# A change to a kernel

A Trainium2 kernel in raw Bass. Each change is traced through the code before it is run; then its result is given, and at the end why.

## The inputs

The reference program's inputs, by name, type and shape:

~~~text
x: float32 [16, 128, 256]
ctx_2048: float32 [16, 128, 256]
mask_BxS2_bk0: bool [16, 128]
L0_ffn_router_w: float32 [256, 16]
L0_ffn_router_b: float32 [16]
L0_ffn_expert_w: float32 [256, 256]
L0_ffn_expert_b: float32 [256]
L1_ffn_w_r: float32 [256]
L1_ffn_b_r: float32 []
L1_ffn_w1: float32 [256, 1024]
L1_ffn_b1: float32 [1024]
L1_ffn_w2: float32 [1024, 256]
L1_ffn_b2: float32 [256]
~~~

## The kernel

This version passes the check below. Parts that the changes do not touch are left out, as marked.

~~~python
from contextlib import ExitStack
import concourse.bass as bass
from concourse import mybir
F32 = mybir.dt.float32
BF16 = mybir.dt.bfloat16
I32 = mybir.dt.int32
U8 = mybir.dt.uint8
ALU = mybir.AluOpType
ACT = mybir.ActivationFunctionType
AX = mybir.AxisListType
P = 128
NB = 16
D = 256
NH = 8
C = P // NH
Q = 32
NU = NB // 2
STEPS = 2 * NH
NE = 16
KE = NB * P // NE
KT = P // 2
DF = 4 * D
NF = DF // P
NG = 4
EPS = 1e-5
MASKED = -1e30
SLOTS = 3
QROWS = 6 * C
SROWS = QROWS + 2
DIGITS = 15
DIGITS_A_TURN = 5
def build_program(nc, x, ctx_2048, mask, router_w, router_b, expert_w, expert_b,
                  w_r, b_r, w1, b1, w2, b2, out):
    with ExitStack() as stack:
        def sb(name, shape, dt=F32):
            return stack.enter_context(nc.sbuf_tensor(name, shape, dt))
        def bank(name):
            return stack.enter_context(nc.psum_tensor(name, [P, 512], F32))
        def sem(name):
            return stack.enter_context(nc.semaphore(name))
        q_parts_dram = nc.dram_tensor("q_parts_dram", (NU, 3, C, NH, 2 * D), BF16, kind="Internal").ap()
        k_parts_dram = nc.dram_tensor("k_parts_dram", (NU, 3, C, NH, 2 * D), BF16, kind="Internal").ap()
        xs = sb("xs", [P, NB, D])
        ctx = sb("ctx", [P, NB, D])
        ctx_stage = sb("ctx_stage", [P, 2, D])
        x_stage = sb("x_stage", [P, 2, D])
        x_new = sb("x_new", [P, 2, D])
        x_new3 = sb("x_new3", [P, 2, D])
# ... lines 49 to 53 left out
        probs = sb("probs", [P, 4, 512])
        mv0 = sb("mv0", [P, 2, 2])
        st = sb("st", [P, 2, 6])
        var16 = sb("var16", [P, 2])
        rstd_q = sb("rstd_q", [P, 2])
        minus_half = sb("minus_half", [P, 2])
        qn = sb("qn", [P, 2, D])
        q_rest = sb("q_rest", [P, 2 * D])
        q_parts = sb("q_parts", [P, 3, 2 * D], BF16)
        k_rest = sb("k_rest", [P, 2 * D])
        k_parts = sb("k_parts", [P, 3, 2 * D], BF16)
        row_max = sb("row_max", [P, 2, 2, NH])
        neg_max = sb("neg_max", [NH, 2, 2, D], BF16)
        low = sb("low", [P, 1])
        high = sb("high", [P, 1])
        num_low = sb("num_low", [P, 2, D])
        sum_high = sb("sum_high", [P, 2, D])
# ... lines 71 to 163 left out
        pick_t_psum = t1_bank[:, 0:P // 2].bitcast(BF16)
        names = """passed kept w_ones x_loaded ctx_loaded staged parts_written stacks_loaded w_small w_big mask_loaded consts_dma
        iota_done ident_done consts_done ones_done k_high k_rest k_mid k_split q_ready q_high q_rest q_mid q_split stats_q var_q root_q
        var1 root1 values_ready even_taken div_step bn1
        scores_ready max_done scorest_ready exp_done pv_done max_t ctx_t vt_done neg_hi neg_done
# ... lines 169 to 173 left out
        s = {n: sem("s_" + n) for n in names}
        neg_loaded = [sem("s_neg_loaded0"), sem("s_neg_loaded1")]
        block = stack.enter_context(nc.Block())
        def is_first(u):
            return isinstance(u, int) and u == 0
        def is_n(u, n):
            return isinstance(u, int) and u == n
        def wait_apart(eng, semaphore, value):
            eng.wait_ge(semaphore, value)
            eng.sem_inc(s["passed"], 1)
        @block.sync
        def _(sp):
            x_rows = x.rearrange("b c n -> c b n")
            ctx_rows = ctx_2048.rearrange("b c n -> c b n")
            def load_stage(u):
                if not is_first(u):
                    sp.wait_ge(s["ctx_t"], u)
                    sp.wait_ge(s["k_split"], u)
                    sp.wait_ge(s["q_split"], u)
                sp.dma_start(ctx_stage[:, :, :], ctx_rows[:, bass.ds(2 * u, 2), :]).then_inc(s["staged"], 16)
                sp.dma_start(x_stage[:, :, :], x_rows[:, bass.ds(2 * u, 2), :]).then_inc(s["staged"], 16)
            def write_k_parts(u):
                sp.wait_ge(s["k_split"], u + 1)
                for part in range(3):
                    sp.dma_start(k_parts_dram[u, part].rearrange("d h n -> h d n"),
                                 k_parts[:, part, :]).then_inc(s["parts_written"], 16)
            def write_q_parts(u):
                sp.wait_ge(s["q_split"], u + 1)
                for part in range(3):
                    sp.dma_start(q_parts_dram[u, part].rearrange("d h n -> h d n"),
                                 q_parts[:, part, :]).then_inc(s["parts_written"], 16)
            def load_stacks(u, reused):
                slot = u % SLOTS
                wait_apart(sp, s["parts_written"], 96 * (u + 1))
                if not is_first(u):
                    wait_apart(sp, s["stacks_loaded"], 96 * u)
                if reused:
                    wait_apart(sp, s["scorest_ready"], STEPS * (u - SLOTS + 1))
                k_rows = k_parts_dram[u].rearrange("p d h n -> (p d) (h n)")
                q_rows = q_parts_dram[u].rearrange("p d h n -> p d (h n)")
                k_to = k_stack[:, slot].rearrange("p h b n -> p (h b n)")
                q_to = q_stack[:, slot].rearrange("p h b n -> p (h b n)")
                n = NH * 2 * D
                sp.dma_start(k_to[0:3 * C], k_rows).then_inc(s["stacks_loaded"], 16)
                sp.dma_start(k_to[3 * C:5 * C], k_rows[0:2 * C]).then_inc(s["stacks_loaded"], 16)
                sp.dma_start(k_to[5 * C:6 * C], k_rows[0:C]).then_inc(s["stacks_loaded"], 16)
                sp.dma_start(q_to[0:3 * C], q_rows[0:1].to_broadcast([3, C, n])).then_inc(s["stacks_loaded"], 16)
                sp.dma_start(q_to[3 * C:5 * C], q_rows[1:2].to_broadcast([2, C, n])).then_inc(s["stacks_loaded"], 16)
                sp.dma_start(q_to[5 * C:6 * C], q_rows[2]).then_inc(s["stacks_loaded"], 16)
            def load_neg_max(u, i):
                wait_apart(sp, s["neg_done"], 2 * u + i + 1)
                for part in range(2):
                    sp.dma_start(q_stack[QROWS + part:QROWS + part + 1, u % SLOTS, :, i, :],
                                 neg_max[:, i, part, :]).then_inc(neg_loaded[i], 16)
            def load_small():
                for half in range(2):
                    sp.dma_start(wr_moving[:, half, 0:D], expert_w[half * P:(half + 1) * P, :]).then_inc(s["w_small"], 16)
                    sp.dma_start(wr_moving[:, half, D:D + NE], router_w[half * P:(half + 1) * P, :]).then_inc(s["w_small"], 16)
                for dst, row in ((eb_rows[:, 0:D], expert_b), (eb_rows[:, D:D + NE], router_b),
                                 (wr_rows[:, :], w_r), (b2_rows[:, :], b2)):
                    sp.dma_start(dst, row.rearrange("(a n) -> a n", a=1).to_broadcast([P, row.shape[0]])).then_inc(s["w_small"], 16)
                sp.dma_start(br_rows[:, :], b_r.to_broadcast([P, 1])).then_inc(s["w_small"], 16)
                with nc.allow_non_contiguous_dma(reason="1024 single biases, one per partition and block"):
                    sp.dma_start(b1s[:, :], b1.rearrange("(k p) -> p k", p=P)).then_inc(s["w_big"], 16)
            load_stage(0)
            sp.dma_start(mask_u8[:, :, :], mask.rearrange("(a b) m -> a b m", a=1).to_broadcast([P, NB, P])).then_inc(s["mask_loaded"], 16)
            sp.wait_ge(s["ones_done"], 1)
            sp.dma_start(k_stack[QROWS:SROWS].rearrange("p s h b n -> p (s h) (b n)"),
                         ones_bf[:, :].unsqueeze(1).to_broadcast([2, SLOTS * NH, 2 * D])).then_inc(s["w_ones"], 16)
            write_k_parts(0)
            write_q_parts(0)
            load_stage(1)
            load_stacks(0, False)
            write_k_parts(1)
            write_q_parts(1)
            load_stage(2)
            load_stacks(1, False)
            sp.dma_start(xs[:, :, :], x_rows).then_inc(s["x_loaded"], 16)
            load_small()
            sp.dma_start(ctx[:, :, :], ctx_rows).then_inc(s["ctx_loaded"], 16)
            def unit(u, more_stage, more_parts, more_max, reused):
                load_neg_max(u, 1)
                if more_parts:
                    write_k_parts(u + 2)
                    write_q_parts(u + 2)
                    if more_stage:
                        load_stage(u + 3)
                    load_stacks(u + 2, reused)
                if more_max:
                    load_neg_max(u + 1, 0)
            unit(0, True, True, True, False)
            unit(1, True, True, True, True)
            with sp.Fori(2, NU - 3) as u:
                unit(u, True, True, True, True)
            unit(NU - 3, False, True, True, True)
            unit(NU - 2, False, False, True, True)
            unit(NU - 1, False, False, False, True)
            sp.wait_ge(s["scorest_ready"], STEPS * NU)
            sp.dma_start(w1s, w1.rearrange("(k p) f -> p k f", p=P)).then_inc(s["w_big"], 16)
            sp.dma_start(w2s, w2.rearrange("(k p) f -> p k f", p=P)).then_inc(s["w_big"], 16)
            def store(t):
                sp.wait_ge(s["f_out"], 2 * t + 2)
                sp.dma_start(out.rearrange("b t n -> t b n")[:, bass.ds(2 * t, 2), :],
                             out_rows[:, bass.ds(2 * t, 2), :]).then_inc(s["out_stored"], 16)
            with sp.Fori(0, NU) as t:
                store(t)
            sp.wait_ge(s["out_stored"], 16 * NU)
        @block.gpsimd
        def _(pool):
            pool.iota(free_i[:, :], pattern=[[1, P]], base=0, channel_multiplier=0).then_inc(s["iota_done"], 1)
            pool.wait_ge(s["iota_done"], 1)
            pool.iota(part_i[:, :], pattern=[[0, 1]], base=0, channel_multiplier=1).then_inc(s["iota_done"], 1)
            pool.wait_ge(s["ones_done"], 1)
            def rest_k(u):
                wait_apart(pool, s["k_high"], u + 1)
                pool.tensor_tensor(k_rest[:, :], ctx_stage[:, :, :].rearrange("p b n -> p (b n)"), k_parts[:, 0, :],
                                   ALU.subtract).then_inc(s["k_rest"], 1)
            def low_k(u):
                wait_apart(pool, s["k_mid"], u + 1)
                pool.tensor_tensor(k_parts[:, 2, :], k_rest[:, :], k_parts[:, 1, :], ALU.subtract).then_inc(s["k_split"], 1)
            def rest_q(u):
                wait_apart(pool, s["q_high"], u + 1)
                pool.tensor_tensor(q_rest[:, :], qn[:, :, :].rearrange("p b n -> p (b n)"), q_parts[:, 0, :],
                                   ALU.subtract).then_inc(s["q_rest"], 1)
            def low_q(u):
                wait_apart(pool, s["q_mid"], u + 1)
                pool.tensor_tensor(q_parts[:, 2, :], q_rest[:, :], q_parts[:, 1, :], ALU.subtract).then_inc(s["q_split"], 1)
            def inverse_root(dst, variance, work, factor, known, summed, ready, n):
                wait_apart(pool, s[known], n + 1)
                pool.tensor_scalar(work, variance, EPS, factor, ALU.add, ALU.mult).then_inc(s[summed], 1)
                wait_apart(pool, s[summed], n + 1)
                pool.tensor_tensor(dst, work, minus_half[:, 0:dst.shape[1]], ALU.pow).then_inc(s[ready], 1)
            def root_q(u):
                inverse_root(rstd_q[:, :], mv0[:, :, 1], var16[:, :], float(C), "stats_q", "var_q", "root_q", u)
            def root_rows(b, i):
                inverse_root(rstd[:, i:i + 1], mv[:, i, 1:2], var_eps[:, i:i + 1], 1.0, "stats1", "var1", "root1", b)
            def keep_rows(rows, b, i):
                pool.tensor_copy(xs[:, b, :], rows[:, i, :]).then_inc(s["kept"], 1)
            def fill_values(b, u, i, first):
                if not first:
                    pool.wait_ge(s["pv_done"], NH * (b - 1))
                wait_apart(pool, s["vt_done"], u + 1)
                for odd in range(2):
                    from_ = vt[:, b, :, :].rearrange("p k (q o c) -> p k q o c", q=NH // 2, o=2)[:, :, :, odd, :]
                    ins = pool.tensor_copy(values_ones[:, i, :, :, odd, odd * C:odd * C + C], from_)
                ins.then_inc(s["values_ready"], 1)
            root_q(0)
            root_q(1)
            fill_values(0, 0, 0, True)
            rest_k(2)
            root_q(2)
            def unit(u, first, parts, more_parts, last):
                if parts:
                    low_k(u + 2)
                    rest_q(u + 2)
                fill_values(2 * u + 1, u, 1, first)
                if parts:
                    low_q(u + 2)
                if not first:
                    root_rows(2 * u - 1, 1)
                    keep_rows(x_new, 2 * u - 1, 1)
                if not last:
                    fill_values(2 * u + 2, u + 1, 0, False)
                root_rows(2 * u, 0)
                keep_rows(x_new, 2 * u, 0)
                if more_parts:
                    rest_k(u + 3)
                    root_q(u + 3)
            unit(0, True, True, True, False)
            with pool.Fori(1, NU - 3) as u:
# ... lines 344 to 349 left out
            def c_roots(t):
                for i in range(2):
                    inverse_root(rstd[:, i:i + 1], mv[:, i, 1:2], var_eps[:, i:i + 1], 1.0,
                                 "c_stats", "c_var", "c_root", 2 * t + i)
# ... lines 354 to 374 left out
        def _(dve):
# ... lines 376 to 381 left out
            def link(ins):
                k[0] += 1
                ins.then_inc(s["consts_done"], 1)
                dve.wait_ge(s["consts_done"], k[0])
            dve.tensor_copy(free_f[:, :], free_i[:, :])
            link(dve.tensor_copy(part_f[:, :], part_i[:, :]))
            dve.tensor_scalar(ident[:, :], free_f[:, :], part_f[:, 0:1], None, ALU.is_equal).then_inc(s["ident_done"], 1)
            dve.wait_ge(s["ident_done"], 1)
            def stats_q(u):
                if not is_first(u):
                    dve.wait_ge(s["q_split"], u)
                dve.wait_ge(s["staged"], 32 * (u + 1))
                for i in range(2):
                    dve.bn_stats(st[:, i, :], x_stage[:, i, :]).then_inc(s["bn_q"], 1)
                wait_apart(dve, s["bn_q"], 2 * u + 2)
                dve.bn_aggr(mv0[:, 0, :], st[:, 0, :])
                dve.bn_aggr(mv0[:, 1, :], st[:, 1, :]).then_inc(s["stats_q"], 1)
            stats_q(0)
            link(dve.tensor_scalar(earlier[:, :], free_f[:, :], part_f[:, 0:1], None, ALU.is_lt))
            dve.tensor_copy(ident_bf[:, :], ident[:, :])
            link(dve.tensor_scalar(work_i[:, :], free_i[:, :], 15, None, ALU.bitwise_and))
            link(dve.tensor_scalar(work_p[:, 0:1], part_i[:, :], 15, None, ALU.bitwise_and))
            link(dve.tensor_scalar(work_p[:, 1:2], part_i[:, :], 4, None, ALU.logical_shift_right))
            dve.tensor_copy(free_lo[:, :], work_i[:, :])
            dve.tensor_copy(part_lo[:, :], work_p[:, 0:1])
            link(dve.tensor_scalar(half_i[:, :], work_p[:, 1:2], 1, None, ALU.bitwise_and))
            link(dve.tensor_copy(high[:, :], half_i[:, :]))
            dve.tensor_scalar(low[:, :], high[:, :], -1.0, 1.0, ALU.mult, ALU.add)
            link(dve.tensor_copy(part_hi[:, :], work_p[:, 1:2]))
            link(dve.tensor_scalar(work_i[:, :], free_i[:, :], 4, None, ALU.logical_shift_right))
            link(dve.tensor_copy(free_hi[:, :], work_i[:, :]))
            dve.tensor_scalar(batch_of[:, :], free_f[:, 0:NH], part_hi[:, 0:1], None, ALU.is_equal)
            link(dve.tensor_scalar(same_expert[:, :], free_lo[:, :], part_lo[:, 0:1], None, ALU.is_equal))
            link(dve.scalar_tensor_tensor(earlier_batch[:, :], free_hi[:, :], part_hi[:, 0:1], same_expert[:, :],
                                          ALU.is_gt, ALU.mult))
            n_consts = k[0]
            def maximum(step, b, h, i, first_h):
                if first_h:
                    dve.wait_ge(s["max_t"], b - 1)
                dve.wait_ge(s["scores_ready"], step + 1)
                dve.tensor_reduce(row_max[:, i, :, h], score_bank[h % 2][:, :].rearrange("p (m n) -> p m n", m=2),
                                  AX.X, ALU.max).then_inc(s["max_done"], 1)
            def neg_low(b, i):
                dve.wait_ge(s["neg_hi"], b + 1)
                dve.scalar_tensor_tensor(neg_max[:, i, 1, :], t0_bank[0:NH, 0:D], -1.0, neg_max[:, i, 0, :],
                                         ALU.mult, ALU.subtract).then_inc(s["neg_done"], 1)
            def scale_q(u):
                dve.wait_ge(s["root_q"], u + 1)
                for i in range(2):
                    ins = dve.tensor_scalar(qn[:, i, :], x_stage[:, i, :], mv0[:, i, 0:1], rstd_q[:, i:i + 1],
                                            ALU.subtract, ALU.mult)
                ins.then_inc(s["q_ready"], 1)
            def gather_parts(b, i):
                odd_heads = pv_bank[i][:, D:2 * D]
                dve.wait_ge(s["even_taken"], b + 1)
                dve.scalar_tensor_tensor(denom[:, i, :], odd_heads, low[:, 0:1], sum_high[:, i, :],
                                         ALU.mult, ALU.add).then_inc(s["div_step"], 1)
                dve.scalar_tensor_tensor(numer[:, i, :], odd_heads, high[:, 0:1], num_low[:, i, :],
                                         ALU.mult, ALU.add).then_inc(s["div_step"], 1)
            def invert(b, i):
                dve.wait_ge(s["div_step"], 5 * b + 1)
                dve.reciprocal(denom_inv[:, i, :], denom[:, i, :]).then_inc(s["div_step"], 1)
            def bring_over(b, i):
                wait_apart(dve, s["div_step"], 5 * b + 3)
                dve.stream_shuffle(out=denom_own[:, i, :], in_=denom_inv[:, i, :],
                                   mask=[(n + C) % Q for n in range(Q)]).then_inc(s["div_step"], 1)
                dve.wait_ge(s["div_step"], 5 * b + 4)
                dve.tensor_tensor(numer[:, i, :], numer[:, i, :], denom_own[:, i, :], ALU.mult).then_inc(s["div_step"], 1)
            def add_x1(b, i, first):
                dve.wait_ge(s["div_step"], 5 * b + 5)
                if is_n(b, 0):
                    dve.wait_ge(s["x_loaded"], 16)
                if not first:
                    dve.wait_ge(s["kept"], b - 1)
                dve.tensor_tensor(x_new[:, i, :], numer[:, i, :], xs[:, b, :], ALU.add).then_inc(s["x1_done"], 1)
                dve.wait_ge(s["x1_done"], b + 1)
                dve.bn_stats(st3[:, i, :], x_new[:, i, :]).then_inc(s["bn1"], 1)
                wait_apart(dve, s["bn1"], b + 1)
                dve.bn_aggr(mv[:, i, :], st3[:, i, :]).then_inc(s["stats1"], 1)
            def scale_rows(b, i, first):
                if not first:
                    dve.wait_ge(s["xn_t"], b - 1)
                dve.wait_ge(s["root1"], b + 1)
                dve.tensor_scalar(xn[:, i, :], x_new[:, i, :], mv[:, i, 0:1], rstd[:, i:i + 1],
                                  ALU.subtract, ALU.mult).then_inc(s["xn_ready"], 1)
            def take_yw(b):
                dve.wait_ge(s["yw_ready"], b + 1)
                if is_n(b, 0):
                    dve.wait_ge(s["w_small"], 16 * 9)
                dve.tensor_tensor(y[:, b, :], t1_bank[:, 0:D], eb_rows[:, 0:D], ALU.add)
                dve.tensor_tensor(logits[:, b, :], t1_bank[:, D:D + NE], eb_rows[:, D:D + NE], ALU.add).then_inc(s["yw_done"], 1)
            def unit(u, first, second, last, parts, more_parts):
                a, b = 2 * u - 1, 2 * u
                for j in range(STEPS):
                    if not last:
                        maximum(STEPS * (u + 1) + j, 2 * (u + 1) + j // NH, j % NH, j // NH, j % NH == 0)
                    if j == 1:
                        neg_low(2 * u + 1, 1)
                    if j == 1 and not first:
                        gather_parts(a, 1)
                    if j == 1 and parts:
                        scale_q(u + 2)
                    if j == 2 and not first:
                        invert(a, 1)
                    if j == 3 and not first:
                        bring_over(a, 1)
                    if j == 4 and not first:
                        add_x1(a, 1, second)
                    if j == 5 and not first:
                        take_yw(2 * u - 2)
                    if j == 6 and not first:
                        scale_rows(a, 1, second)
                    if j == 9 and not last:
                        neg_low(2 * u + 2, 0)
                    if j == 9:
                        gather_parts(b, 0)
                    if j == 10:
                        invert(b, 0)
                    if j == 11:
                        bring_over(b, 0)
                    if j == 12:
                        add_x1(b, 0, first)
                    if j == 13 and not first:
                        take_yw(a)
                    if j == 14:
                        scale_rows(b, 0, first)
                    if j == 15 and more_parts:
                        stats_q(u + 3)
            def split_first(u):
                high, middle = k_parts[:, 0, :], k_parts[:, 1, :]
                dve.wait_ge(s["k_high"], u + 1)
                dve.tensor_tensor(k_rest[:, :], ctx_stage[:, :, :].rearrange("p b n -> p (b n)"), high,
                                  ALU.subtract).then_inc(s["k_rest"], 1)
                scale_q(u)
                dve.wait_ge(s["k_mid"], u + 1)
                dve.tensor_tensor(k_parts[:, 2, :], k_rest[:, :], middle, ALU.subtract).then_inc(s["k_split"], 1)
                high, middle = q_parts[:, 0, :], q_parts[:, 1, :]
                dve.wait_ge(s["q_high"], u + 1)
                dve.tensor_tensor(q_rest[:, :], qn[:, :, :].rearrange("p b n -> p (b n)"), high,
                                  ALU.subtract).then_inc(s["q_rest"], 1)
                dve.wait_ge(s["q_mid"], u + 1)
                dve.tensor_tensor(q_parts[:, 2, :], q_rest[:, :], middle, ALU.subtract).then_inc(s["q_split"], 1)
            split_first(0)
            dve.wait_ge(s["mask_loaded"], 16)
            dve.tensor_scalar(mask_bias[:, :, :], mask_u8[0:1, :, :], -1.0, -MASKED, ALU.add, ALU.mult)
            dve.tensor_reduce(valid[:, :], mask_u8[:, :, :], AX.X, ALU.max)
            stats_q(1)
            split_first(1)
            for j in range(2):
                maximum(j, 0, j, 0, False)
            with dve.Fori(1, NH // 2) as q:
                for j in range(2):
                    dve.wait_ge(s["scores_ready"], 2 * q + j + 1)
                    dve.tensor_reduce(row_max[:, 0, :, 2 * q + j],
                                      score_bank[j][:, :].rearrange("p (m n) -> p m n", m=2),
                                      AX.X, ALU.max).then_inc(s["max_done"], 1)
            neg_low(0, 0)
            with dve.Fori(0, NH // 2) as q:
                for j in range(2):
                    dve.wait_ge(s["scores_ready"], NH + 2 * q + j + 1)
                    dve.tensor_reduce(row_max[:, 1, :, 2 * q + j],
                                      score_bank[j][:, :].rearrange("p (m n) -> p m n", m=2),
                                      AX.X, ALU.max).then_inc(s["max_done"], 1)
            stats_q(2)
            unit(0, True, False, False, True, True)
            unit(1, False, True, False, True, True)
            with dve.Fori(2, NU - 3) as u:
                unit(u, False, False, False, True, True)
            unit(NU - 3, False, False, False, True, False)
            unit(NU - 2, False, False, False, False, False)
            unit(NU - 1, False, False, True, False, False)
            gather_parts(NB - 1, 1)
            invert(NB - 1, 1)
            bring_over(NB - 1, 1)
            add_x1(NB - 1, 1, False)
            take_yw(NB - 2)
            scale_rows(NB - 1, 1, False)
            take_yw(NB - 1)
            k[0] = n_consts
            dve.wait_ge(s["yw_done"], NB)
            link(dve.tensor_reduce(lg_max[:, :], logits[:, :, :], AX.X, ALU.max))
            dve.tensor_tensor(logits[:, :, :], logits[:, :, :], lg_max[:, :].unsqueeze(2).to_broadcast([P, NB, NE]),
                              ALU.subtract).then_inc(s["sh_exp"], 1)
            dve.wait_ge(s["sh_exp"], 2)
            link(dve.tensor_reduce(lg_sum[:, :], logits[:, :, :], AX.X, ALU.add))
            link(dve.reciprocal(lg_inv[:, :], lg_sum[:, :]))
            dve.tensor_tensor(logits[:, :, :], logits[:, :, :], lg_inv[:, :].unsqueeze(2).to_broadcast([P, NB, NE]),
                              ALU.mult).then_inc(s["sh_exp"], 1)
            dve.memset(thr[:, :], 0)
            dve.memset(taken[:, :], 0)
# ... lines 572 to 579 left out
            with dve.Fori(0, DIGITS // DIGITS_A_TURN) as turn:
                for n in (turn * DIGITS_A_TURN + r for r in range(DIGITS_A_TURN)):
# ... lines 582 to 590 left out
                    dve.scalar_tensor_tensor(reached[:, :], t1_bank[:, 0:3], float(KE), trial[:, 0, :],
                                             ALU.is_ge, ALU.mult, accum_out=digit[:, :]).then_inc(s["cand_ready"], 1)
                    dve.wait_ge(s["cand_ready"], 4 * n + 3)
                    dve.tensor_copy(taken[:, :], digit[:, :]).then_inc(s["cand_ready"], 1)
# ... lines 595 to 602 left out
            for g in range(2):
                link(dve.tensor_tensor_scan(running[:, g, :], ones[:, :], equal[:, g, :], 0.0, ALU.mult, ALU.add))
            dve.tensor_copy(totals[:, :], running[:, :, P - 1]).then_inc(s["eq_counted"], 1)
            dve.wait_ge(s["gt_total"], 1)
            dve.wait_ge(s["eq_total"], 1)
            link(dve.tensor_scalar(need[:, :], t1_bank[:, 3:4], -1.0, float(KE), ALU.mult, ALU.add))
            link(dve.tensor_copy(base[:, :], t1_bank[:, 4:6]))
            link(dve.tensor_tensor(base[:, 1:2], t1_bank[:, 6:7], base[:, 1:2], ALU.add))
            for g in range(2):
                link(dve.tensor_scalar(running[:, g, :], running[:, g, :], base[:, g:g + 1], need[:, 0:1], ALU.add, ALU.is_le))
            link(dve.tensor_tensor(equal[:, :, :], equal[:, :, :], running[:, :, :], ALU.mult))
            link(dve.tensor_tensor(above[:, :, :], above[:, :, :], equal[:, :, :], ALU.add))
            dve.tensor_tensor(gated[:, :, :], above[:, :, :], st_probs[:, :, :], ALU.mult).then_inc(s["gated_ready"], 1)
            dve.wait_ge(s["gate_t"], 1)
            link(dve.tensor_copy(gate[:, :], t0_bank[:, 0:NB]))
            def c_stats(t, first):
                for i in range(2):
# ... lines 620 to 622 left out
                    else:
                        dve.wait_ge(s["c_x3"], b - 1)
                    dve.scalar_tensor_tensor(x_new[:, i, :], y[:, b, :], gate[:, bass.ds(b, 1)], xs[:, b, :],
                                             ALU.mult, ALU.add).then_inc(s["c_bn"], 1)
                for i in range(2):
                    dve.wait_ge(s["c_bn"], 4 * t + 1 + i)
# ... lines 629 to 632 left out
            def c_scale(b, i, first):
                if not first:
                    dve.wait_ge(s["c_xn_t"], b - 1)
                dve.wait_ge(s["c_root"], b + 1)
                dve.tensor_scalar(xn[:, i, :], x_new[:, i, :], mv[:, i, 0:1], rstd[:, i:i + 1],
                                  ALU.subtract, ALU.mult).then_inc(s["c_xn"], 1)
            def d_scale(b, i, first):
                if not first:
                    dve.wait_ge(s["d_gath"], b - 1)
                dve.wait_ge(s["d_root"], b + 1)
                dve.tensor_scalar(z[:, i, :], x_new3[:, i, :], mv3[:, i, 0:1], rstd3[:, i:i + 1],
                                  ALU.subtract, ALU.mult).then_inc(s["d_z"], 1)
            def c_max(b, i):
                dve.wait_ge(s["c_scores"], b + 1)
                dve.tensor_reduce(sc_max[:, i:i + 1], c_bank[i][:, 256:384], AX.X, ALU.max).then_inc(s["c_max"], 1)
                dve.wait_ge(s["c_max"], b + 1)
                dve.tensor_scalar(sc_bias[:, i:i + 1], sc_max[:, i:i + 1], -(D ** -0.5), None,
                                  ALU.mult).then_inc(s["c_bias"], 1)
            def c_add(t, first):
                for i in range(2):
                    dve.wait_ge(s["c_exp"], 2 * t + i + 1)
                    dve.reciprocal(sc_inv[:, i:i + 1], sc_sum[:, i:i + 1]).then_inc(s["c_coef"], 1)
                for i in range(2):
                    dve.wait_ge(s["c_coef"], 4 * t + 1 + i)
                    dve.tensor_tensor(sc_coef[:, i:i + 1], sc_inv[:, i:i + 1], valid[:, bass.ds(2 * t + i, 1)],
                                      ALU.mult).then_inc(s["c_coef"], 1)
                for i in range(2):
                    b = 2 * t + i
# ... lines 661 to 664 left out
                    dve.scalar_tensor_tensor(x_new3[:, i, :], c_bank[i][:, 0:D], sc_coef[:, i:i + 1], x_new[:, i, :],
                                             ALU.mult, ALU.add).then_inc(s["c_x3"], 1)
            def d_stats(b, i):
                dve.wait_ge(s["c_x3"], b + 1)
                dve.bn_stats(st3[:, i, :], x_new3[:, i, :]).then_inc(s["d_bn"], 1)
                wait_apart(dve, s["d_bn"], b + 1)
                dve.bn_aggr(mv3[:, i, :], st3[:, i, :]).then_inc(s["d_stats"], 1)
            def d_score(b, i):
                dve.wait_ge(s["d_z"], b + 1)
                dve.tensor_tensor_reduce(out=z_work[:, i, :], in0=z[:, i, :], in1=wr_rows[:, :], scale=1.0, scalar=0.0,
                                         op0=ALU.mult, op1=ALU.add, accum_out=score0[:, i:i + 1]).then_inc(s["d_dot"], 1)
                dve.wait_ge(s["d_dot"], b + 1)
                dve.tensor_tensor(score[:, i:i + 1], score0[:, i:i + 1], br_rows[:, :], ALU.add).then_inc(s["d_score"], 1)
            def d_pick(t, first):
# ... lines 679 to 683 left out
                for i in range(2):
                    dve.wait_ge(s["d_rank"], 6 * t + 1 + i)
                    dve.scalar_tensor_tensor(cmp_work[:, i, :], row[i], score[:, i:i + 1], earlier[:, :], ALU.is_equal, ALU.mult,
                                             accum_out=rank_eq[:, i:i + 1]).then_inc(s["d_rank"], 1)
                for i in range(2):
# ... lines 689 to 696 left out
            def f_take(t, first):
                if not first:
                    dve.wait_ge(s["f_sc"], 2 * t)
                dve.wait_ge(s["f_y"], t + 1)
                dve.tensor_tensor(taken_out[:, :], y_bank[:, 0:D], b2_rows[:, :], ALU.add).then_inc(s["f_taken"], 1)
            def f_add(b, i):
                dve.wait_ge(s["kept"], NB + b + 1)
                dve.wait_ge(s["f_sc"], b + 1)
                dve.tensor_tensor(out_rows[:, b, :], put_bank[i][:, 0:D], xs[:, b, :],
                                  ALU.add).then_inc(s["f_out"], 1)
            def turn(v, c, d, f, o, more_c):
# ... lines 708 to 745 left out
        def _(act):
            def exponential(t, j, first):
                act.wait_ge(s["scorest_ready"], t + 1)
                if not first:
                    act.wait_ge(s["pv_done"], t - 3)
                act.activation(probs[:, j % 4, :], scoret_bank[j % 2][:, :], ACT.Exp).then_inc(s["exp_done"], 1)
            def neg_high(b, u, i):
                act.wait_ge(s["max_t"], b + 1)
                if not is_first(u):
                    act.wait_ge(neg_loaded[i], 32 * u)
                act.mul(neg_max[:, i, 0, :], t0_bank[0:NH, 0:D], -1.0).then_inc(s["neg_hi"], 1)
            def take_vt(u):
                act.wait_ge(s["ctx_t"], u + 1)
                act.copy(vt[:, bass.ds(2 * u, 2), :, :].rearrange("p b k c -> p (b k c)"),
                         t0_bank[:, :]).then_inc(s["vt_done"], 1)
            def high_k(u):
                if not is_first(u):
                    act.wait_ge(s["parts_written"], 96 * u)
                act.wait_ge(s["staged"], 32 * (u + 1))
                act.copy(k_parts[:, 0, :], ctx_stage[:, :, :].rearrange("p b n -> p (b n)")).then_inc(s["k_high"], 1)
            def mid_k(u):
                act.wait_ge(s["k_rest"], u + 1)
                act.copy(k_parts[:, 1, :], k_rest[:, :]).then_inc(s["k_mid"], 1)
            def high_q(u):
                act.wait_ge(s["q_ready"], u + 1)
                act.copy(q_parts[:, 0, :], qn[:, :, :].rearrange("p b n -> p (b n)")).then_inc(s["q_high"], 1)
            def mid_q(u):
                act.wait_ge(s["q_rest"], u + 1)
                act.copy(q_parts[:, 1, :], q_rest[:, :]).then_inc(s["q_mid"], 1)
            def take_even(b, i, first):
                act.wait_ge(s["pv_done"], NH * (b + 1))
                if not first:
                    act.wait_ge(s["div_step"], 5 * (b - 1))
                act.mul(sum_high[:, i, :], pv_bank[i][:, 0:D], high[:, 0:1])
                act.mul(num_low[:, i, :], pv_bank[i][:, 0:D], low[:, 0:1]).then_inc(s["even_taken"], 1)
            def take_xnt(b, i, first):
                act.wait_ge(s["xn_t"], b + 1)
                if not first:
                    act.wait_ge(s["yw_ready"], b - 1)
                act.copy(xnt[:, i].rearrange("p k t -> p (k t)"), t1_bank[:, 0:D]).then_inc(s["xnt_copied"], 1)
# ... lines 786 to 797 left out
            for part in range(2):
                act.dma_start(q_stack[QROWS + part:QROWS + part + 1, 0, :, 0, :],
                              neg_max[:, 0, part, :]).then_inc(neg_loaded[0], 16)
            high_k(2)
            def unit(u, first, second, last, parts, more_parts):
                for j in range(STEPS):
                    exponential(STEPS * u + j, j, first and j < 4)
                    if j == 0 and not first:
                        take_even(2 * u - 1, 1, second)
                    if j == 0 and parts:
                        mid_k(u + 2)
                    if j == 0:
                        neg_high(2 * u + 1, u, 1)
                    if j == 2 and not first:
                        take_xnt(2 * u - 2, 0, second)
                    if j == 2 and parts:
                        high_q(u + 2)
                    if j == 4 and parts:
                        mid_q(u + 2)
                    if j == 6 and parts:
                        take_vt(u + 2)
                    if j == 8:
                        take_even(2 * u, 0, first)
                    if j == 9 and not last:
                        neg_high(2 * u + 2, u + 1, 0)
                    if j == 10 and not first:
                        take_xnt(2 * u - 1, 1, second)
                    if j == 13 and more_parts:
                        high_k(u + 3)
# ... lines 827 to 884 left out
        def _(pe):
            def scores(step, u, b_in, h, free):
                if free is not None:
                    pe.wait_ge(s["max_done"], free)
                slot = u % SLOTS
                for m in range(2):
                    ins = pe.matmul(score_bank[h % 2][:, m * D:(m + 1) * D],
                                    q_stack[0:QROWS, slot, h, b_in, m * P:(m + 1) * P],
                                    k_stack[0:QROWS, slot, h, b_in, :], start=True, stop=True)
                ins.then_inc(s["scores_ready"], 1)
            def scores_t(t, u, j, free):
                b_in, h = j // NH, j % NH
                if free:
                    pe.wait_ge(s["exp_done"], t - 1)
                if h == 0:
                    pe.wait_ge(neg_loaded[b_in], 32 * (u + 1))
                slot = u % SLOTS
                for k in range(2):
                    ins = pe.matmul(scoret_bank[j % 2][:, k * D:(k + 1) * D],
                                    k_stack[0:SROWS, slot, h, b_in, k * P:(k + 1) * P],
                                    q_stack[0:SROWS, slot, h, b_in, :], start=True, stop=True)
                ins.then_inc(s["scorest_ready"], 1)
# ... lines 907 to 919 left out
            def max_t(b, i):
                pe.wait_ge(s["max_done"], NH * (b + 1))
                for m in range(2):
                    ins = pe.transpose(t0_bank[0:NH, m * P:(m + 1) * P], row_max[:, i, m, :], ident[:, :])
                ins.then_inc(s["max_t"], 1)
            def ctx_t(u):
                pe.wait_ge(s["staged"], 32 * (u + 1))
                for i in range(2):
                    for k in range(2):
                        ins = pe.transpose(t0_bank[:, (2 * i + k) * P:(2 * i + k + 1) * P],
                                           ctx_stage[:, i, k * P:(k + 1) * P], ident[:, :])
                ins.then_inc(s["ctx_t"], 1)
            def xn_t(b, i):
                pe.wait_ge(s["xn_ready"], b + 1)
                for k in range(2):
                    ins = pe.transpose(t1_bank[:, k * P:(k + 1) * P], xn[:, i, k * P:(k + 1) * P], ident[:, :])
                ins.then_inc(s["xn_t"], 1)
            def yw(b, i):
                pe.wait_ge(s["xnt_copied"], b + 1)
                for k in range(2):
                    ins = pe.matmul(t1_bank[:, 0:D + NE], xnt[:, i, k, :], wr_moving[:, k, :],
                                    start=(k == 0), stop=(k == 1))
                ins.then_inc(s["yw_ready"], 1)
# ... lines 943 to 957 left out
            scores_t(1, 0, 1, False)
            def unit(u, first, second, last, parts):
                for j in range(STEPS):
                    if j < STEPS - 2:
                        scores_t(STEPS * u + j + 2, u, j + 2, True)
                    elif not last:
                        scores_t(STEPS * (u + 1) + j - 14, u + 1, j - 14, True)
                    if not last:
                        if j == 0:
                            pe.wait_ge(s["stacks_loaded"], 96 * (u + 2))
                        scores(STEPS * (u + 1) + j, u + 1, j // NH, j % NH, STEPS * (u + 1) + j - 1)
                    if j == 0:
                        pe.wait_ge(s["neg_done"], 2 * u + 1)
                        max_t(2 * u + 1, 1)
                    if j == 8 and not last:
                        if parts:
                            pe.wait_ge(s["vt_done"], u + 3)
                        else:
                            pe.wait_ge(s["neg_done"], 2 * u + 2)
                        max_t(2 * u + 2, 0)
                    values(STEPS * u + j, 2 * u + j // NH, j, first)
                    if j == 0 and not first:
                        if not second:
                            pe.wait_ge(s["yw_done"], 2 * u - 2)
                        xn_t(2 * u - 2, 0)
                    if j == 4 and not first:
                        if second:
                            pe.wait_ge(s["w_small"], 16 * 9)
                        yw(2 * u - 2, 0)
                    if j == 4 and parts:
                        pe.wait_ge(s["neg_done"], 2 * u + 2)
                        ctx_t(u + 2)
                    if j == 8 and not first:
                        pe.wait_ge(s["yw_done"], 2 * u - 1)
                        xn_t(2 * u - 1, 1)
                    if j == 11 and not first:
                        yw(2 * u - 1, 1)
# ... lines 995 to 1023 left out
            def hidden(t, h):
                for k in range(2):
                    ins = pe.matmul(hid_bank[h // 4][:, (h % 4) * P:(h % 4 + 1) * P], w1s[:, k, h * P:(h + 1) * P],
                                    zg[:, k, bass.ds(P * t, P)], start=(k == 0), stop=(k == 1))
                ins.then_inc(s["f_h"], 1)
            def turn(v, c, d, f, o):
                t = v - 2
                if f:
                    if is_n(v, 2):
                        pe.wait_ge(s["w_big"], 16 * 3)
                    pe.wait_ge(s["d_zg"], 2 * t + 2)
                    if not is_n(v, 2):
                        pe.wait_ge(s["f_gelu"], NF * t)
                    for h in range(0, 2):
                        hidden(t, h)
                for i in range(2):
                    if c:
                        b = 2 * v + i
                        pe.wait_ge(s["c_xn"], b + 1)
                        if not is_n(v, 0):
                            pe.wait_ge(s["c_x3"], b - 1)
                        for k in range(2):
# ... lines 1046 to 1064 left out
                if d:
                    for i in range(2):
                        b = 2 * v - 2 + i
                        pe.wait_ge(s["d_score"], b + 1)
                        if not is_n(v, 1):
                            pe.wait_ge(s["d_zg"], b - 1)
                        pe.transpose(d_bank[i][:, 0:P], score[:, i:i + 1].to_broadcast([P, P]), ident[:, :]).then_inc(s["d_row"], 1)
                if f:
                    for h in range(4, 6):
                        hidden(t, h)
                if c:
                    for i in range(2):
                        pe.wait_ge(s["c_exp"], 2 * v + i + 1)
                        pe.transpose(c_bank[i][:, 384:512], attn[:, i, :], ident[:, :]).then_inc(s["c_attn_t"], 1)
                if f:
                    for h in range(6, 8):
                        hidden(t, h)
                if c:
                    for i in range(2):
                        b = 2 * v + i
                        pe.wait_ge(s["c_attnt"], b + 1)
                        pe.matmul(c_bank[i][:, 0:D], attn_t[:, i, :], ctx[:, b, :], start=True, stop=True).then_inc(s["c_read"], 1)
                if d:
                    for i in range(2):
                        b = 2 * v - 2 + i
                        pe.wait_ge(s["d_pick"], b + 1)
                        for k in range(2):
                            ins = pe.matmul(d_bank[i][:, P + k * KT:P + (k + 1) * KT], z[:, i, k * P:(k + 1) * P],
                                            pick[:, i, :], start=True, stop=True)
                        ins.then_inc(s["d_gath"], 1)
                if f:
                    pe.wait_ge(s["d_pickbf"], 2 * t + 2)
                    if not is_n(v, 2):
                        pe.wait_ge(s["f_out"], 2 * t)
                    pe.transpose(pick_t_psum, pick_bf[:, bass.ds(2 * t, 2), :].rearrange("p b k -> p (b k)"),
                                 ident_bf[:, :]).then_inc(s["f_pt"], 1)
                    if not is_n(v, 2):
                        pe.wait_ge(s["f_taken"], t)
                    for h in range(NF):
# ... lines 1104 to 1114 left out
_INS = ['x', 'ctx_2048', 'mask_BxS2_bk0', 'L0_ffn_router_w', 'L0_ffn_router_b', 'L0_ffn_expert_w',
        'L0_ffn_expert_b', 'L1_ffn_w_r', 'L1_ffn_b_r', 'L1_ffn_w1', 'L1_ffn_b1', 'L1_ffn_w2', 'L1_ffn_b2']
_OUTS = [((16, 128, 256), 'float32')]
def kernel(**inputs):
# ... lines 1119 to 1124 left out
    for name in _INS:
# ... lines 1126 to 1129 left out
        args.append(nc.dram_tensor(f"in_{name}_dram", a.shape, _mybir.dt.from_np(a.dtype), kind="ExternalInput").ap())
    for i, (shape, dtype) in enumerate(_OUTS):
        dt = _mybir.dt.from_np(_np.dtype(dtype))
        args.append(nc.dram_tensor(f"out_{i}_dram", shape, dt, kind="ExternalOutput").ap())
# ... lines 1134 to 1137 left out
~~~

## The check

Each version is built for the chip and then run in the instruction-level simulator with its race detector on. The run must end, and the outputs must be finite and agree with the reference within bounds. A version can fail by a data race, a semaphore race, a deadlock, NaN or inf, wrong values, a read of memory that it has not written, or a refusal by the build. The simulator fills memory that was never written with NaN and refuses most reads of bytes that still belong to an earlier tile.

## Change 1, to the kernel above

~~~diff
--- before.py
+++ after.py
@@ -192,6 +192,8 @@
                     sp.wait_ge(s["q_split"], u)
                 sp.dma_start(ctx_stage[:, :, :], ctx_rows[:, bass.ds(2 * u, 2), :]).then_inc(s["staged"], 16)
                 sp.dma_start(x_stage[:, :, :], x_rows[:, bass.ds(2 * u, 2), :]).then_inc(s["staged"], 16)
+            def load_x(u):
+                sp.dma_start(xs[:, bass.ds(2 * u, 2), :], x_rows[:, bass.ds(2 * u, 2), :]).then_inc(s["x_loaded"], 16)
             def write_k_parts(u):
                 sp.wait_ge(s["k_split"], u + 1)
                 for part in range(3):
@@ -248,18 +250,21 @@
             write_q_parts(1)
             load_stage(2)
             load_stacks(1, False)
-            sp.dma_start(xs[:, :, :], x_rows).then_inc(s["x_loaded"], 16)
+            sp.wait_ge(neg_loaded[0], 32)
+            load_x(0)
             load_small()
-            sp.dma_start(ctx[:, :, :], ctx_rows).then_inc(s["ctx_loaded"], 16)
-            def unit(u, more_stage, more_parts, more_max, reused):
+            def unit(u, more_stage, more_parts, more_x, reused):
                 load_neg_max(u, 1)
+                if more_x:
+                    wait_apart(sp, s["x_loaded"], 16 * (u + 1))
+                    load_x(u + 1)
                 if more_parts:
                     write_k_parts(u + 2)
                     write_q_parts(u + 2)
                     if more_stage:
                         load_stage(u + 3)
                     load_stacks(u + 2, reused)
-                if more_max:
+                if more_x:
                     load_neg_max(u + 1, 0)
             unit(0, True, True, True, False)
             unit(1, True, True, True, True)
@@ -269,6 +274,7 @@
             unit(NU - 2, False, False, True, True)
             unit(NU - 1, False, False, False, True)
             sp.wait_ge(s["scorest_ready"], STEPS * NU)
+            sp.dma_start(ctx[:, :, :], ctx_rows).then_inc(s["ctx_loaded"], 16)
             sp.dma_start(w1s, w1.rearrange("(k p) f -> p k f", p=P)).then_inc(s["w_big"], 16)
             sp.dma_start(w2s, w2.rearrange("(k p) f -> p k f", p=P)).then_inc(s["w_big"], 16)
             def store(t):
@@ -396,7 +402,28 @@
                 wait_apart(dve, s["bn_q"], 2 * u + 2)
                 dve.bn_aggr(mv0[:, 0, :], st[:, 0, :])
                 dve.bn_aggr(mv0[:, 1, :], st[:, 1, :]).then_inc(s["stats_q"], 1)
+            def scale_q(u):
+                dve.wait_ge(s["root_q"], u + 1)
+                for i in range(2):
+                    ins = dve.tensor_scalar(qn[:, i, :], x_stage[:, i, :], mv0[:, i, 0:1], rstd_q[:, i:i + 1],
+                                            ALU.subtract, ALU.mult)
+                ins.then_inc(s["q_ready"], 1)
+            def split_first(u):
+                high, middle = k_parts[:, 0, :], k_parts[:, 1, :]
+                dve.wait_ge(s["k_high"], u + 1)
+                dve.tensor_tensor(k_rest[:, :], ctx_stage[:, :, :].rearrange("p b n -> p (b n)"), high,
+                                  ALU.subtract).then_inc(s["k_rest"], 1)
+                scale_q(u)
+                dve.wait_ge(s["k_mid"], u + 1)
+                dve.tensor_tensor(k_parts[:, 2, :], k_rest[:, :], middle, ALU.subtract).then_inc(s["k_split"], 1)
+                high, middle = q_parts[:, 0, :], q_parts[:, 1, :]
+                dve.wait_ge(s["q_high"], u + 1)
+                dve.tensor_tensor(q_rest[:, :], qn[:, :, :].rearrange("p b n -> p (b n)"), high,
+                                  ALU.subtract).then_inc(s["q_rest"], 1)
+                dve.wait_ge(s["q_mid"], u + 1)
+                dve.tensor_tensor(q_parts[:, 2, :], q_rest[:, :], middle, ALU.subtract).then_inc(s["q_split"], 1)
             stats_q(0)
+            split_first(0)
             link(dve.tensor_scalar(earlier[:, :], free_f[:, :], part_f[:, 0:1], None, ALU.is_lt))
             dve.tensor_copy(ident_bf[:, :], ident[:, :])
             link(dve.tensor_scalar(work_i[:, :], free_i[:, :], 15, None, ALU.bitwise_and))
@@ -425,12 +452,6 @@
                 dve.wait_ge(s["neg_hi"], b + 1)
                 dve.scalar_tensor_tensor(neg_max[:, i, 1, :], t0_bank[0:NH, 0:D], -1.0, neg_max[:, i, 0, :],
                                          ALU.mult, ALU.subtract).then_inc(s["neg_done"], 1)
-            def scale_q(u):
-                dve.wait_ge(s["root_q"], u + 1)
-                for i in range(2):
-                    ins = dve.tensor_scalar(qn[:, i, :], x_stage[:, i, :], mv0[:, i, 0:1], rstd_q[:, i:i + 1],
-                                            ALU.subtract, ALU.mult)
-                ins.then_inc(s["q_ready"], 1)
             def gather_parts(b, i):
                 odd_heads = pv_bank[i][:, D:2 * D]
                 dve.wait_ge(s["even_taken"], b + 1)
@@ -447,10 +468,9 @@
                                    mask=[(n + C) % Q for n in range(Q)]).then_inc(s["div_step"], 1)
                 dve.wait_ge(s["div_step"], 5 * b + 4)
                 dve.tensor_tensor(numer[:, i, :], numer[:, i, :], denom_own[:, i, :], ALU.mult).then_inc(s["div_step"], 1)
-            def add_x1(b, i, first):
+            def add_x1(b, u, i, first):
                 dve.wait_ge(s["div_step"], 5 * b + 5)
-                if is_n(b, 0):
-                    dve.wait_ge(s["x_loaded"], 16)
+                dve.wait_ge(s["x_loaded"], 16 * (u + 1))
                 if not first:
                     dve.wait_ge(s["kept"], b - 1)
                 dve.tensor_tensor(x_new[:, i, :], numer[:, i, :], xs[:, b, :], ALU.add).then_inc(s["x1_done"], 1)
@@ -486,7 +506,7 @@
                     if j == 3 and not first:
                         bring_over(a, 1)
                     if j == 4 and not first:
-                        add_x1(a, 1, second)
+                        add_x1(a, u - 1, 1, second)
                     if j == 5 and not first:
                         take_yw(2 * u - 2)
                     if j == 6 and not first:
@@ -500,28 +520,13 @@
                     if j == 11:
                         bring_over(b, 0)
                     if j == 12:
-                        add_x1(b, 0, first)
+                        add_x1(b, u, 0, first)
                     if j == 13 and not first:
                         take_yw(a)
                     if j == 14:
                         scale_rows(b, 0, first)
                     if j == 15 and more_parts:
                         stats_q(u + 3)
-            def split_first(u):
-                high, middle = k_parts[:, 0, :], k_parts[:, 1, :]
-                dve.wait_ge(s["k_high"], u + 1)
-                dve.tensor_tensor(k_rest[:, :], ctx_stage[:, :, :].rearrange("p b n -> p (b n)"), high,
-                                  ALU.subtract).then_inc(s["k_rest"], 1)
-                scale_q(u)
-                dve.wait_ge(s["k_mid"], u + 1)
-                dve.tensor_tensor(k_parts[:, 2, :], k_rest[:, :], middle, ALU.subtract).then_inc(s["k_split"], 1)
-                high, middle = q_parts[:, 0, :], q_parts[:, 1, :]
-                dve.wait_ge(s["q_high"], u + 1)
-                dve.tensor_tensor(q_rest[:, :], qn[:, :, :].rearrange("p b n -> p (b n)"), high,
-                                  ALU.subtract).then_inc(s["q_rest"], 1)
-                dve.wait_ge(s["q_mid"], u + 1)
-                dve.tensor_tensor(q_parts[:, 2, :], q_rest[:, :], middle, ALU.subtract).then_inc(s["q_split"], 1)
-            split_first(0)
             dve.wait_ge(s["mask_loaded"], 16)
             dve.tensor_scalar(mask_bias[:, :, :], mask_u8[0:1, :, :], -1.0, -MASKED, ALU.add, ALU.mult)
             dve.tensor_reduce(valid[:, :], mask_u8[:, :, :], AX.X, ALU.max)
@@ -553,7 +558,7 @@
             gather_parts(NB - 1, 1)
             invert(NB - 1, 1)
             bring_over(NB - 1, 1)
-            add_x1(NB - 1, 1, False)
+            add_x1(NB - 1, NU - 1, 1, False)
             take_yw(NB - 2)
             scale_rows(NB - 1, 1, False)
             take_yw(NB - 1)
@@ -1080,6 +1085,8 @@
                     for h in range(6, 8):
                         hidden(t, h)
                 if c:
+                    if is_n(v, 0):
+                        pe.wait_ge(s["ctx_loaded"], 16)
                     for i in range(2):
                         b = 2 * v + i
                         pe.wait_ge(s["c_attnt"], b + 1)
~~~

### Trace

1. Hunks in order.
 - SP gains `load_x(u)`: writes rows 2u, 2u+1 of `xs`, `x_loaded` +16 per call.
 - SP prologue: the whole `xs` load becomes `sp.wait_ge(neg_loaded[0], 32)` plus `load_x(0)`; the early `ctx` load goes. SP `unit`: `more_max` is renamed `more_x`, with a wait on `x_loaded` and `load_x(u + 1)`.
 - SP tail: `ctx` is loaded after `scorest_ready` reaches `STEPS * NU`.
 - DVE: `scale_q` and `split_first` are defined earlier, and `split_first(0)` runs before the remaining constants.
 - DVE: the old `scale_q` goes; `add_x1` takes `u` and always waits `x_loaded` for `16 * (u + 1)`; its three callers change; the old `split_first` and its first call go.
 - PE: `turn` gains a wait on `ctx_loaded` at v = 0.

2. Does `load_x` cover all of `xs`? `load_x(0)` is in the prologue. The units with `more_x` True are 0, 1, the loop 2 to 4 (NU − 3 = 5 excluded), 5 and 6; unit 7 passes False. These issue `load_x(1)` to `load_x(7)`, so rows 0 to 15 are each written once. The semaphore ends at 128. The slice `bass.ds(2 * u, 2)` has the same form as in `load_stage`, register `u` included, and the destination is [128, 2, 256], equal to the source.

3. Can a wait on `x_loaded` be met by a mixture of two DMAs? The Trainium skill's DMA page warns that two DMAs in flight on one semaphore let a threshold pass before the first has landed. Here SP runs `wait_apart(sp, s["x_loaded"], 16 * (u + 1))` before `load_x(u + 1)`. For u = 0 it waits 16, then the second load raises the value from 16 to 32; for u = 3 it waits 64; for u = 6 it waits 112 and the last reaches 128. Only one load is ever in flight, so each threshold means exactly that all loads up to it landed.

4. Does `add_x1` wait for the right pair?
 - Unit 0, j = 12: `add_x1(0, 0, 0, first)` waits 16, rows 0 and 1 landed.
 - Unit 1, j = 4: b = 1, `u - 1` = 0, waits 16. At j = 12, b = 2, waits 32, rows 2 and 3 landed.
 - Unit 4: b = 7 with 3 waits 64, rows 6 and 7; b = 8 with 4 waits 80, rows 8 and 9.
 - Tail: `add_x1(NB - 1, NU - 1, 1, False)` waits 128, row 15.
 
 Every caller passes four arguments, and the body still uses `b` and `i` as before.

5. Can `load_x` overwrite rows that Pool has kept, or race with `keep_rows`? `keep_rows(x_new, b, 0)` writes `xs[:, b, :]` after `root_rows`, which waits `stats1` at b + 1. DVE raises `stats1` after `x1_done`, after its wait on `x_loaded`. So Pool's write of row b follows both the load of row b and DVE's read of it; a later `load_x` touches other rows.

6. Does the new SP wait on `neg_loaded[0]` close a cycle? ACT increments it with its two printed DMAs, 16 each, so 32 is both complete. SP's own increments of it, `load_neg_max(u + 1, 0)`, come later in SP's order, so no other increment can meet 32. The chain back: ACT's DMAs need `neg_low(0, 0)` on DVE, which needs block 0's maxima, which need stacks of unit 0. SP has by then issued stage 0 to 2, parts 0 and 1, stacks 0 and 1, mask and ones. DVE's printed lines up to `neg_low(0, 0)` wait on `mask_loaded`, `staged`, `root_q`, `k_high`, `k_mid`, `q_high`, `q_mid`, `scores_ready` and `neg_hi`: none needs `xs`, `ctx` or `load_small`. Parts of the ACT and PE prologues are left out; the printed lines show no dependency on a moved load.

7. Is `load_small` late for its users? PE first waits `w_small` for 144 in unit 1, j = 4, and DVE in unit 1, j = 5. SP issues its nine `w_small` DMAs (4 + 4 + 1) before its unit 0. SP's wait does not depend on unit 1. `b1s` still counts one of the three `w_big` increments.

8. Can SP's wait inside `unit` stall the pipeline for ever? It needs only the previous `load_x`, a DMA with no further condition. DVE unit u at j = 12 needs `load_x(u)`, issued in SP unit u − 1 after `load_neg_max(u - 1, 1)`. That needs `neg_done` at 2u, raised by DVE in unit u − 1 at j = 1. No circle.

9. Does moving `split_first(0)` ahead of the constants hang? It waits ACT's `k_high`, `k_mid`, `q_high`, `q_mid` and Pool's `root_q`. `root_q(0)` on Pool comes after the iotas and `ones_done`, then `stats_q` 1, which `stats_q(0)` has just raised. None of the moved-past constants increments `ones_done`, so that increment is not delayed. ACT's own start is partly left out; at u = 0 the printed `high_k`, `mid_k`, `high_q` and `mid_q` wait only on staging and on DVE steps inside `split_first`. `ident_done` has been raised before it, so PE's `ctx_t` transposes can run.

10. Are DVE's neighbours still safe, since the Vector engine page says order alone does not protect a read after write? `k_rest` is read after `k_mid`, whose ACT copy waited on `k_rest`. `scale_q(0)` reads `mv0` after `root_q`, which Pool raised after `stats_q`. `q_rest` is read after `q_mid` in the same manner. After the move, `earlier` reads `free_f` and `part_f`, written before the `link` wait. The link count `k[0]` is unchanged because no link sits in the moved block. `stats_q(1)` waits `q_split` 1 before overwriting `mv0`.

11. Do readers of the delayed constants lose an ordering? `low` and `high` are read by ACT in `take_even`, after `pv_done`. That follows the exponentials, which follow `scorest_ready`, which PE raises after `neg_loaded`, after DVE's `neg_low(0, 0)`. Those constants and their links precede `neg_low(0, 0)` in DVE's order. DVE's own reads in `gather_parts` come far later.

12. Is the late `ctx` load ordered with its reader? SP issues it after `scorest_ready` 256, all of PE's unit work, and no printed line of the attention units reads `ctx`; `ctx_t` reads `ctx_stage`. The printed reader is `pe.matmul(c_bank[i][:, 0:D], attn_t[:, i, :], ctx[:, b, :]...)`, and the new wait for 16 at v = 0 precedes the first. `turn` already tests `is_n(v, 0)` for its first trip, so later trips follow on PE's own queue. Could the wait block the 256 steps? All `scores_t` belong to the units that produce the values normalised before phase C, so they precede it. `ctx` is its own `sb` buffer, while `w1s` and `w2s` still wait on the same line. PE lines in `turn` are partly left out and cannot be checked for another `ctx` read.

13. Legality: only existing operand forms recur; DMAs remain SP copies into SBUF, and no new tensor is allocated.

14. Weighing: no fault followed to a failure. The riskiest new access is `add_x1` reading `xs[:, b, :]` while later rows load, closed by `dve.wait_ge(s["x_loaded"], 16 * (u + 1))` together with SP's one-at-a-time wait. The remaining doubt is a hang through an unseen prologue wait on a moved load or constant. The forecast is that the version passes.

Verdict before the run: it passes the check (chance of passing: 86 in 100).

### Result

The version passed the check.

## Why change 1 passed

A near version failed with a semaphore race:

~~~text
SemaphoreRace: DVE (I-988) waits for semaphore $103 s_x_loaded >= 16, which can be met by SP (I-102) (incremented it to 16) and also by SP (I-117) (incremented it to 32): on hardware the wait may pass after either.
~~~

From that version to this one:

~~~diff
--- before.py
+++ after.py
@@ -257,4 +257,5 @@
                 load_neg_max(u, 1)
                 if more_x:
+                    wait_apart(sp, s["x_loaded"], 16 * (u + 1))
                     load_x(u + 1)
                 if more_parts:
@@ -1085,4 +1086,6 @@
                         hidden(t, h)
                 if c:
+                    if is_n(v, 0):
+                        pe.wait_ge(s["ctx_loaded"], 16)
                     for i in range(2):
                         b = 2 * v + i
~~~

The change splits one `xs` load into eight `load_x` calls that all raise `x_loaded`, so the easiest break is a threshold filled by the wrong load. The line that prevents it stands in SP's `unit`: `wait_apart(sp, s["x_loaded"], 16 * (u + 1))` before `load_x(u + 1)`. In unit 0, SP waits for 16 before it issues `load_x(1)`. Only one load is ever in flight, and 16 can come from `load_x(0)` alone. `add_x1` then waits `16 * (u + 1)` for the pair that it reads.

The near version lacked that line, and also PE's wait on `ctx_loaded`, which the message does not concern. Its message shows the effect of the first: a DVE wait for `s_x_loaded` >= 16 could be met by SP (I-102), to 16, or by SP (I-117), to 32. These are likely `load_x(0)` and `load_x(1)`, and I-988 likely an `add_x1` of block 0 or 1.

The rule comes from the message and from the Trainium skill's page on DMA bandwidth and descriptors: engines finish independently, so two DMAs in flight on one semaphore can fill a count before the first has landed. The passing kernel before the change had a single 16-count load of `xs`, so its threshold could be met in one way only.

On a chip. No chip run of this version is shown, and a pass in the simulator leaves that open.

The trace in hindsight. The forecast was right. Step 3 decided it: it names the hazard that the near version showed and the line that closes it. Step 2's eight loads and final 128 recount correctly, as do step 4's thresholds 16, 32, 64, 80 and 128.

Step 12 is false in "after `scorest_ready` 256" and "the 256 steps": `STEPS` is 16 and `NU` is 8, so `STEPS * NU` is 128. "all of PE's unit work" is also false: the last `scores_t` is issued at j = 13 of unit 7, and `values` calls follow it. `ctx` being its own buffer, with PE waiting on `ctx_loaded`, still holds.

Step 6's list of DVE's printed waits up to `neg_low(0, 0)` is incomplete: it leaves out `ident_done`, `bn_q`, `consts_done` and the `q_split` wait of `stats_q(1)`. DVE raises all four itself there, so the step's conclusion stands.

Steps 6, 9 and 12 rested partly on left-out ACT and PE lines; the pass settles those doubts for the simulator.

To carry over. When one DMA load is split into several that raise the same semaphore, check for each threshold that a consumer waits for that every later load is ordered after the loads which the threshold counts, as by the issuer's wait here, or after the consumer's wait, so that the threshold can be met by one set of loads only.
